# Pool-queue preamble of the indirect row scatter and gather in the second expert layer

A Trainium2 kernel in raw Bass, reviewed for correctness before it was run.

## The reference

~~~python
import numpy as np
import jax
import jax.numpy as jnp
def _softmax(x, axis=-1):
    return jax.nn.softmax(x, axis=axis)
def _gelu(x):
    return jax.nn.gelu(x, approximate=True)
def _silu(x):
    return jax.nn.silu(x)
def _sigmoid(x):
    return jax.nn.sigmoid(x)
def _layernorm(x, axis=-1, eps=1e-05):
    m = jnp.mean(x, axis=axis, keepdims=True)
    v = jnp.var(x, axis=axis, keepdims=True)
    return (x - m) / jnp.sqrt(v + eps)
def _scatter_add(tgt, idx, src, axis=0):
    return tgt.at[idx].add(src)
def _segment_sum(src, seg, n):
    return jax.ops.segment_sum(src, seg, n)
kernel_name = 'mk_xattn_ffn_d2_seqx_r8_54e696'
def setup_inputs(seed: int=0):
    np.random.seed(seed)
    _w = jnp.asarray
    def _rec_inputs():
        import jax
        import jax.numpy as jnp
        _rk = jax.random.key(seed)
        x = -0.0002928 + 1 * jax.random.normal(jax.random.fold_in(_rk, 1), (32, 128, 128), jnp.float32)
        _lenS = 128 - jax.random.randint(jax.random.fold_in(_rk, 7), (32,), 0, max(1, 128 // 4) + 1, jnp.int32)
        _lenS2 = 128 - jax.random.randint(jax.random.fold_in(_rk, 8), (32,), 0, max(1, 128 // 4) + 1, jnp.int32)
        _ctx_1024P = jax.random.normal(jax.random.fold_in(_rk, 11), (32, 16, 128), jnp.float32)
        _ctx_1024c = jax.random.dirichlet(jax.random.fold_in(_rk, 511), 0.3 * jnp.ones((16,), jnp.float32), (32, 128))
        _ctx_1024t = jnp.einsum('bsk,bkd->bsd', _ctx_1024c, _ctx_1024P)
        _ctx_1024t = _ctx_1024t * jax.lax.rsqrt(jnp.mean(jnp.square(_ctx_1024t)) + 1e-12) * 0.953939
        ctx_1024 = -1.39393e-06 + 0.999914 * (_ctx_1024t + 0.3 * jax.random.normal(jax.random.fold_in(_rk, 611), (32, 128, 128), jnp.float32))
        return (x, ctx_1024)
    x, ctx_1024 = _rec_inputs()
    def _L0_xattn_setup():
        import jax, jax.numpy as jnp
        import numpy as np
        D_MODEL = 128
        N_HEAD = 16
        N_D = D_MODEL // N_HEAD
        key = jax.random.key(seed)
        ks = jax.random.split(key, 11)
        B, T, D = (2, 256, D_MODEL)
        s = 1.0 / np.sqrt(D)
        return {'q': jax.random.normal(ks[0], (B, T, D), jnp.float32), 'k': jax.random.normal(ks[1], (B, T, D), jnp.float32), 'v': jax.random.normal(ks[2], (B, T, D), jnp.float32), 'w_q': jax.random.normal(ks[3], (D, D), jnp.float32) * s, 'b_q': jax.random.normal(ks[4], (D,), jnp.float32) * 0.01, 'w_k': jax.random.normal(ks[5], (D, D), jnp.float32) * s, 'b_k': jax.random.normal(ks[6], (D,), jnp.float32) * 0.01, 'w_v': jax.random.normal(ks[7], (D, D), jnp.float32) * s, 'b_v': jax.random.normal(ks[8], (D,), jnp.float32) * 0.01, 'w_o': jax.random.normal(ks[9], (D, D), jnp.float32) * s, 'b_o': jax.random.normal(ks[10], (D,), jnp.float32) * 0.01}
    _L0_xattn_all = _L0_xattn_setup()
    _L0_xattn_in = {k: v for k, v in _L0_xattn_all.items() if k in ('w_q', 'b_q', 'w_k', 'b_k', 'w_v', 'b_v', 'w_o', 'b_o')}
    del _L0_xattn_all
    def _L0_ffn_setup():
        import jax, jax.numpy as jnp
        import numpy as np
        B, S, H, E = (2, 1024, 128, 8)
        SCALE = 0.5
        key = jax.random.key(seed)
        k1, k2 = jax.random.split(key)
        x = jax.random.normal(k1, (B, S, H), dtype=jnp.float32)
        gate_w = jax.random.normal(k2, (E, H), dtype=jnp.float32) * 0.02
        coeff = SCALE * (1.0 + 0.05 * jnp.arange(E, dtype=jnp.float32))
        expert_w = coeff[:, None, None] * jnp.eye(H, dtype=jnp.float32)
        return {'x': x, 'gate_w': gate_w, 'expert_w': expert_w}
    _L0_ffn_all = _L0_ffn_setup()
    _L0_ffn_in = {k: v for k, v in _L0_ffn_all.items() if k in ('gate_w', 'expert_w')}
    del _L0_ffn_all
    def _L1_xattn_setup():
        import jax, jax.numpy as jnp
        import numpy as np
        HIDDEN = 128
        HEADS = 16
        HEAD_DIM = HIDDEN // HEADS
        key = jax.random.key(seed)
        ks = jax.random.split(key, 11)
        B, T, D = (2, 256, HIDDEN)
        s = 1.0 / np.sqrt(D)
        return {'query': jax.random.normal(ks[0], (B, T, D), jnp.float32), 'key': jax.random.normal(ks[1], (B, T, D), jnp.float32), 'value': jax.random.normal(ks[2], (B, T, D), jnp.float32), 'Wq': jax.random.normal(ks[3], (D, D), jnp.float32) * s, 'bq': jnp.zeros((D,), jnp.float32), 'Wk': jax.random.normal(ks[4], (D, D), jnp.float32) * s, 'bk': jnp.zeros((D,), jnp.float32), 'Wv': jax.random.normal(ks[5], (D, D), jnp.float32) * s, 'bv': jnp.zeros((D,), jnp.float32), 'Wo': jax.random.normal(ks[6], (D, D), jnp.float32) * s, 'bo': jnp.zeros((D,), jnp.float32)}
    _L1_xattn_all = _L1_xattn_setup()
    _L1_xattn_in = {k: v for k, v in _L1_xattn_all.items() if k in ('Wq', 'bq', 'Wk', 'bk', 'Wv', 'bv', 'Wo', 'bo')}
    del _L1_xattn_all
    def _L1_ffn_setup():
        import jax, jax.numpy as jnp
        import numpy as np
        NUM_EXPERTS = 8
        TOP_K = 2
        B, T, D, F = (4, 256, 128, 352)
        key = jax.random.key(seed)
        ks = jax.random.split(key, 5)
        return {'x': jax.random.normal(ks[0], (B, T, D), dtype=jnp.float32), 'router_w': jax.random.normal(ks[1], (D, NUM_EXPERTS), dtype=jnp.float32) * 0.02, 'gate_proj': jax.random.normal(ks[2], (NUM_EXPERTS, D, F), dtype=jnp.float32) * 0.02, 'up_proj': jax.random.normal(ks[3], (NUM_EXPERTS, D, F), dtype=jnp.float32) * 0.02, 'down_proj': jax.random.normal(ks[4], (NUM_EXPERTS, F, D), dtype=jnp.float32) * 0.02}
    _L1_ffn_all = _L1_ffn_setup()
    _L1_ffn_in = {k: v for k, v in _L1_ffn_all.items() if k in ('router_w', 'gate_proj', 'up_proj', 'down_proj')}
    del _L1_ffn_all
    return {'x': x, 'ctx_1024': ctx_1024, 'L0_xattn_w_q': _L0_xattn_in['w_q'], 'L0_xattn_b_q': _L0_xattn_in['b_q'], 'L0_xattn_w_k': _L0_xattn_in['w_k'], 'L0_xattn_b_k': _L0_xattn_in['b_k'], 'L0_xattn_w_v': _L0_xattn_in['w_v'], 'L0_xattn_b_v': _L0_xattn_in['b_v'], 'L0_xattn_w_o': _L0_xattn_in['w_o'], 'L0_xattn_b_o': _L0_xattn_in['b_o'], 'L0_ffn_gate_w': _L0_ffn_in['gate_w'], 'L0_ffn_expert_w': _L0_ffn_in['expert_w'], 'L1_xattn_Wq': _L1_xattn_in['Wq'], 'L1_xattn_bq': _L1_xattn_in['bq'], 'L1_xattn_Wk': _L1_xattn_in['Wk'], 'L1_xattn_bk': _L1_xattn_in['bk'], 'L1_xattn_Wv': _L1_xattn_in['Wv'], 'L1_xattn_bv': _L1_xattn_in['bv'], 'L1_xattn_Wo': _L1_xattn_in['Wo'], 'L1_xattn_bo': _L1_xattn_in['bo'], 'L1_ffn_router_w': _L1_ffn_in['router_w'], 'L1_ffn_gate_proj': _L1_ffn_in['gate_proj'], 'L1_ffn_up_proj': _L1_ffn_in['up_proj'], 'L1_ffn_down_proj': _L1_ffn_in['down_proj']}
def reference(x, ctx_1024, L0_xattn_w_q, L0_xattn_b_q, L0_xattn_w_k, L0_xattn_b_k, L0_xattn_w_v, L0_xattn_b_v, L0_xattn_w_o, L0_xattn_b_o, L0_ffn_gate_w, L0_ffn_expert_w, L1_xattn_Wq, L1_xattn_bq, L1_xattn_Wk, L1_xattn_bk, L1_xattn_Wv, L1_xattn_bv, L1_xattn_Wo, L1_xattn_bo, L1_ffn_router_w, L1_ffn_gate_proj, L1_ffn_up_proj, L1_ffn_down_proj):
    import jax
    import jax.numpy as jnp
    def _L0_xattn_ref(q, k, v, w_q, b_q, w_k, b_k, w_v, b_v, w_o, b_o):
        import jax, jax.numpy as jnp
        import numpy as np
        D_MODEL = 128
        N_HEAD = 16
        N_D = D_MODEL // N_HEAD
        B, T, D = q.shape
        H, Dh = (N_HEAD, N_D)
        qp = q @ w_q.T + b_q
        kp = k @ w_k.T + b_k
        vp = v @ w_v.T + b_v
        qh = qp.reshape(B, T, H, Dh).transpose(0, 2, 1, 3)
        kh = kp.reshape(B, T, H, Dh).transpose(0, 2, 1, 3)
        vh = vp.reshape(B, T, H, Dh).transpose(0, 2, 1, 3)
        scale = 1.0 / jnp.sqrt(jnp.asarray(Dh, qh.dtype))
        score = jnp.einsum('bhqd,bhkd->bhqk', qh, kh) * scale
        attn = jax.nn.softmax(score, axis=-1)
        out = jnp.einsum('bhqk,bhkd->bhqd', attn, vh)
        out = out.transpose(0, 2, 1, 3).reshape(B, T, D)
        return out @ w_o.T + b_o
    def _L0_ffn_ref(x, gate_w, expert_w):
        import jax, jax.numpy as jnp
        import numpy as np
        B, S, H, E = (2, 1024, 128, 8)
        SCALE = 0.5
        scores = jnp.einsum('bsh,eh->bse', x, gate_w)
        chosen = jnp.argmax(scores, axis=-1)
        onehot = jax.nn.one_hot(chosen, gate_w.shape[0], dtype=x.dtype)
        expert_out = jnp.einsum('bsh,efh->bsef', x, expert_w)
        return x + jnp.einsum('bsef,bse->bsf', expert_out, onehot)
    def _L1_xattn_ref(query, key, value, Wq, bq, Wk, bk, Wv, bv, Wo, bo):
        import jax, jax.numpy as jnp
        import numpy as np
        HIDDEN = 128
        HEADS = 16
        HEAD_DIM = HIDDEN // HEADS
        B, Tq, D = query.shape
        Tk = key.shape[1]
        H, Hd = (HEADS, HEAD_DIM)
        Q = (query @ Wq + bq).reshape(B, Tq, H, Hd).transpose(0, 2, 1, 3)
        K = (key @ Wk + bk).reshape(B, Tk, H, Hd).transpose(0, 2, 1, 3)
        V = (value @ Wv + bv).reshape(B, Tk, H, Hd).transpose(0, 2, 1, 3)
        scale = jnp.sqrt(jnp.asarray(Hd, Q.dtype))
        scores = jnp.einsum('bhqd,bhkd->bhqk', Q, K) / scale
        causal = jnp.triu(jnp.ones((Tq, Tk), bool), k=1)
        scores = jnp.where(causal[None, None], jnp.asarray(-jnp.inf, scores.dtype), scores)
        attn = jax.nn.softmax(scores, axis=-1)
        out = jnp.einsum('bhqk,bhkd->bhqd', attn, V)
        out = out.transpose(0, 2, 1, 3).reshape(B, Tq, D)
        return out @ Wo + bo
    def _L1_ffn_ref(x, router_w, gate_proj, up_proj, down_proj):
        import jax, jax.numpy as jnp
        import numpy as np
        NUM_EXPERTS = 8
        TOP_K = 2
        B, T, D, F = (4, 256, 128, 352)
        scores = jnp.einsum('btd,de->bte', x, router_w).astype(jnp.float32)
        probs = jax.nn.softmax(scores, axis=-1)
        routing_weights, routing_idx = jax.lax.top_k(probs, TOP_K)
        routing_weights = (routing_weights / jnp.sum(routing_weights, axis=-1, keepdims=True)).astype(x.dtype)
        one_hot = jax.nn.one_hot(routing_idx, NUM_EXPERTS, dtype=x.dtype)
        expert_w = jnp.einsum('btke,btk->bte', one_hot, routing_weights)
        dispatched = jnp.einsum('btd,btke->bted', x, one_hot)
        gate = jnp.einsum('bted,edf->btef', dispatched, gate_proj)
        up = jnp.einsum('bted,edf->btef', dispatched, up_proj)
        acts = jax.nn.silu(gate) * up
        expert_out = jnp.einsum('btef,efd->bted', acts, down_proj)
        return jnp.einsum('bted,bte->btd', expert_out, expert_w)
    x = x + _L0_xattn_ref(_layernorm(x, axis=-1), ctx_1024, ctx_1024, L0_xattn_w_q, L0_xattn_b_q, L0_xattn_w_k, L0_xattn_b_k, L0_xattn_w_v, L0_xattn_b_v, L0_xattn_w_o, L0_xattn_b_o)
    x = x + _L0_ffn_ref(_layernorm(x, axis=-1), L0_ffn_gate_w, L0_ffn_expert_w)
    x = x + _L1_xattn_ref(_layernorm(x, axis=-1), ctx_1024, ctx_1024, L1_xattn_Wq, L1_xattn_bq, L1_xattn_Wk, L1_xattn_bk, L1_xattn_Wv, L1_xattn_bv, L1_xattn_Wo, L1_xattn_bo)
    x = x + _L1_ffn_ref(_layernorm(x, axis=-1), L1_ffn_router_w, L1_ffn_gate_proj, L1_ffn_up_proj, L1_ffn_down_proj)
    return x
_drawn_inputs = setup_inputs
def setup_inputs(seed=0):
    import zlib
    import numpy as np
    out = dict(_drawn_inputs(seed))
    spreads = {'L1_xattn_bq': (0.0, 0.8),
     'L1_xattn_bk': (0.0, 0.8),
     'L1_xattn_bv': (0.0, 0.1),
     'L1_xattn_bo': (0.0, 0.1)}
    factors = {'L0_xattn_b_q': 8.0,
     'L0_xattn_b_k': 8.0,
     'L0_xattn_b_v': 5.698,
     'L0_xattn_b_o': 5.574,
     'L0_ffn_gate_w': 2.702,
     'L1_ffn_router_w': 8.0,
     'L1_ffn_gate_proj': 8.0,
     'L1_ffn_up_proj': 8.0,
     'L1_ffn_down_proj': 8.0}
    for name, (base, spread) in spreads.items():
        noise = np.random.default_rng([zlib.crc32(name.encode()), seed]).standard_normal(out[name].shape)
        drawn = base * np.exp(spread * noise) if base else spread * noise
        out[name] = jnp.asarray(drawn.astype(out[name].dtype))
    for name, factor in factors.items():
        out[name] = (out[name] * factor).astype(out[name].dtype)
    return out
~~~

## The kernel before

This version passed the check below.

Parts that the change does not touch are left out, as marked.

~~~python
from contextlib import ExitStack
import concourse.bass as bass
from concourse import mybir
ALU = mybir.AluOpType
ACT = mybir.ActivationFunctionType
AX_X = mybir.AxisListType.X
F32 = mybir.dt.float32
BF16 = mybir.dt.bfloat16
FP16 = mybir.dt.float16
I32 = mybir.dt.int32
B = 32
T = 128
D = 128
H = 16
DH = D // H
G = 4
NG = B // G
GT = G * T
VW = 3 * DH + 1
Q_PARTS = (0, 0, 0, 1, 1, 2)
K_PARTS = (0, 1, 2, 0, 1, 0)
PROD = DH * len(Q_PARTS)
ROWS = 128
MAX_ROW = ROWS - 2
C4 = 4
NC = H // C4
E = 8
F = 352
FCH = ((0, 128), (128, 128), (256, 96))
SLOTS = 2 * B + E
NEG = -1e30
EPS = 1e-5
# ... lines 33 to 60 left out
FIRST, LAST = Group(0, 0), Group(NG // 2 - 1, 1)
NQ = SLOTS // G
LAST_TILES = Group(NQ // 2 - 1, 1)
def build(nc, a, out):
    ctx = ExitStack()
    in_use = []
    def sem(name):
        in_use.append(nc.alloc_semaphore(name=name))
# ... lines 69 to 73 left out
    def scratch(name, shape, dt):
        return nc.dram_tensor(name, shape, dt, kind="Internal").ap()
    with ctx:
        def sb(name, shape, dt=F32, to=ctx):
            return to.enter_context(nc.sbuf_tensor(name, shape, dt))
        bank = [ctx.enter_context(nc.psum_tensor(f"bank{i}", [128, 512], F32)) for i in range(8)]
# ... lines 80 to 108 left out
        kk = [sb(f"kk{p}", [ROWS, H, GT], BF16) for p in range(2)]
        minus_half, epsilon = sb("minus_half", [128, G]), sb("epsilon", [128, G])
        pool_cell, dve_cell = sb("pool_cell", [128, NC]), sb("dve_cell", [128, 1])
        rank = sb("expert_rank", [128, G, E])
        def prepare():
            loaded, zeroed, ones_set = sem("p_loaded"), sem("p_zeroed"), sem("p_ones")
            turned, kept, made, counted = sem("p_turned"), sem("p_kept"), sem("p_made"), sem("p_counted")
            with ExitStack() as own, nc.Block() as block:
# ... lines 117 to 135 left out
                def _(pool):
# ... lines 137 to 142 left out
                    pool.memset(minus_half[:], -0.5).then_inc(made, 1)
                    pool.memset(epsilon[:], EPS)
                    pool.memset(pool_cell[:], 0.0)
                    for e in range(E):
                        pool.memset(rank[:, :, e], float(E - e))
# ... lines 148 to 188 left out
        def row_rstd(pool, g, ln):
            pool.wait_ge(ln.mv_s, g.n + 1)
            pool.tensor_tensor(ln.veps[g.p][:], ln.mv[g.p][:, :, 1], epsilon[:], ALU.add).then_inc(ln.veps_s, 1)
            pool.wait_ge(ln.veps_s, g.n + 1)
            pool.tensor_tensor(ln.rstd[g.p][:], ln.veps[g.p][:], minus_half[:], ALU.pow).then_inc(ln.rstd_s, 1)
        def row_apply(dve, g, src, ln):
            dve.wait_ge(ln.rstd_s, g.n + 1)
            for t in range(G):
                last = dve.tensor_scalar(ln.xn[g.p][:, t, :], src[:, t, :], ln.mv[g.p][:, t, 0:1],
                                         ln.rstd[g.p][:, t:t + 1], ALU.subtract, ALU.mult)
            last.then_inc(ln.xn_s, 1)
        class Norm:
# ... lines 201 to 208 left out
        def project():
            KEYS = 2
            FILLS = 3
            FILL = SLOTS * D // FILLS
# ... lines 213 to 405 left out
        def attention(l, x_src, x_dst):
# ... lines 407 to 417 left out
            QK_IN, VX_IN = 16 * 2 * len(Q_PARTS), 16 * 2
            with ExitStack() as own, nc.Block() as block:
# ... lines 420 to 622 left out
                def _(dve):
# ... lines 624 to 637 left out
                    def normalise(q):
# ... lines 639 to 646 left out
                        dve.tensor_tensor(o_n[q.p][:].rearrange("q (h d) -> q h d", d=DH), o_sum[q.p][:],
                                          rec[q.p][:].unsqueeze(2).broadcast_to([128, H, DH]), ALU.mult
                                          ).then_inc(norm_s, 1)
                    def add(q):
# ... lines 651 to 695 left out
                def _(pool):
# ... lines 697 to 700 left out
                    def mask(q, c):
                        pool.wait_ge(exp_s, q.m * NC + c + 1)
                        pool.tensor_tensor(pool_cell[:, c:c + 1], epsilon[:, 0:1], epsilon[:, 0:1], ALU.mult)
                        pool.affine_select(out=probs[c][:], in_=probs[c][:], compare_op=ALU.is_ge, fill=0.0, base=0,
                                           pattern=[[0, C4], [1, T]], channel_multiplier=-1).then_inc(masked_s, 1)
# ... lines 706 to 718 left out
        def experts0(x_src, x_dst):
# ... lines 720 to 726 left out
            with ExitStack() as own, nc.Block() as block:
# ... lines 728 to 791 left out
                def _(dve):
# ... lines 793 to 799 left out
                    def route(g):
# ... lines 801 to 806 left out
                        dve.wait_ge(tie_s, g.n + 1)
                        dve.tensor_tensor(ranked[p][:], tie[p][:], rank[:], ALU.mult).then_inc(rank_s, 1)
                        dve.wait_ge(rank_s, g.n + 1)
                        dve.tensor_reduce(best[p][:], ranked[p][:], AX_X, ALU.max).then_inc(best_s, 1)
# ... lines 811 to 814 left out
                    def choose(g, e):
                        dve.wait_ge(hot_ps, g.n * E + e + 1)
                        dve.wait_ge(y_ps, earlier(g.n * E + e - 1))
                        dve.tensor_tensor(chosen[e % 2][:], hot_bank[e % 2][:], xn_t[g.p][:], ALU.mult).then_inc(chosen_s, 1)
                    def add(g):
                        dve.wait_ge(z_ps, g.n + 1)
# ... lines 821 to 1010 left out
                        if not first:
                            store_scores(g.before())
                    load(FIRST)
                    sp.dma_start(router_w[:], a["L1_ffn_router_w"]).then_inc(router_in, 16)
                    body(FIRST, first=True)
                    middle_groups(sp, body)
                    store(LAST)
                    store_scores(LAST.before())
                    store_scores(LAST)
                    for p in range(2):
                        sp.wait_ge(n_out[p], 16 * (NG // 2))
                        sp.wait_ge(sc_out[p], 16 * (NG // 2))
                @block.gpsimd
                def _(pool):
                    all_groups(pool, lambda g: row_rstd(pool, g, ln))
                @block.vector
                def _(dve):
                    def body(g):
                        dve.wait_ge(x_in[g.p], g.turn * 16 + 16)
                        row_stats(dve, g, x_g[g.p], ln)
                        dve.wait_ge(turned, earlier(g.n - 1))
                        dve.wait_ge(n_out[g.p], earlier(g.turn * 16))
                        row_apply(dve, g, x_g[g.p], ln)
                    all_groups(dve, body)
                @block.tensor
                def _(pe):
                    def turn(g):
                        pe.wait_ge(ln.xn_s, g.n + 1)
                        pe.wait_ge(kept, earlier(g.n - 1))
                        for t in range(G):
                            mm = pe.transpose(t_bank[g.p][:, t * T:(t + 1) * T], ln.xn[g.p][:, t, :], ident[:])
                        mm.then_inc(turned, 1)
                    def score(g):
                        pe.wait_ge(kept, g.n + 1)
                        pe.wait_ge(sc_s, earlier(g.n - 1))
                        for t in range(G):
                            mm = pe.matmul(sc_bank[g.p][:, t * E:(t + 1) * E], xn_t[g.p][:, t * T:(t + 1) * T], router_w[:],
                                           start=True, stop=True)
                        mm.then_inc(sc_ps, 1)
                    def body(g):
                        turn(g.after())
                        score(g)
                    pe.wait_ge(router_in, 16)
                    turn(FIRST)
                    body(FIRST)
                    middle_groups(pe, body)
                    score(LAST)
                @block.scalar
                def _(act):
                    def keep_turned(g):
                        act.wait_ge(turned, g.n + 1)
                        act.wait_ge(sc_ps, earlier(g.n - 1))
                        act.copy(xn_t[g.p][:], t_bank[g.p][:]).then_inc(kept, 1)
                    def keep_scores(g):
                        act.wait_ge(sc_ps, g.n + 1)
                        act.wait_ge(sc_out[g.p], earlier(g.turn * 16))
                        act.copy(sc[g.p][:], sc_bank[g.p][:, 0:G * E]).then_inc(sc_s, 1)
                    def body(g):
                        keep_turned(g.after())
                        keep_scores(g)
                    keep_turned(FIRST)
                    body(FIRST)
                    middle_groups(act, body)
                    keep_scores(LAST)
        def place_rows(tile_expert):
            s = lambda name: sem(f"pr_{name}")
            sc_in, small, exp_s, both_s, count_ps, out_s = (
                s(k) for k in ("sc_in", "small", "exp", "both", "count_ps", "out"))
            with ExitStack() as mine, nc.Block() as block:
                new = lambda name, shape, dt=F32: sb(f"pr{name}", shape, dt, mine)
                BE = [128, B, E]
                scores, shifted, probs, left, ranked, pos = (new(k, BE) for k in ("sc", "sh", "pr", "lf", "rk", "ps"))
                hot = [new(f"hot{k}", BE) for k in range(2)]
                both, scan = new("both", BE, BF16), [new(f"scan{i}", BE) for i in range(2)]
                top, total, over, best = (new(k, [128, B]) for k in ("top", "total", "over", "best"))
                high = [new(f"high{k}", [128, B]) for k in range(2)]
                share, place, place_i = new("share", [128, B, 2]), new("place", [128, B, 2]), new("pli", [128, B * 2], I32)
                tiles, first = new("tiles", [128, E]), new("first", [128, E])
                ends = [new(f"ends{i}", [128, E]) for i in range(2)]
                more, passed, expert = new("more", [128, E, B]), new("passed", [128, SLOTS, E]), new("ex", [128, SLOTS])
                before_ps, tile_ps = (bank[i][:, 0:B * E].rearrange("t (b e) -> t b e", e=E) for i in range(2))
                exp_at = 2
                @block.sync
                def _(sp):
                    sp.dma_start(scores[:], scores_d.rearrange("t (b e) -> t b e", e=E)).then_inc(sc_in, 16)
                    sp.wait_ge(out_s, 1)
                    sp.dma_start(share_d, share[:].rearrange("t b k -> t (b k)")).then_inc(sc_in, 16)
                    sp.dma_start(place_d, place_i[:]).then_inc(sc_in, 16)
                    sp.wait_ge(sc_in, 48)
                @block.tensor
                def _(pe):
                    pe.wait_ge(both_s, 1)
                    flat = both[:].rearrange("t b e -> t (b e)")
                    pe.matmul(bank[0][:, 0:B * E], earlier_tokens[:], flat, start=True, stop=True).then_inc(count_ps, 1)
                    pe.matmul(bank[1][:, 0:B * E], all_tokens[:], flat, start=True, stop=True).then_inc(count_ps, 1)
                @block.scalar
                def _(act):
                    act.wait_ge(small, exp_at)
                    act.activation(probs[:], shifted[:], ACT.Exp).then_inc(exp_s, 1)
                @block.vector
                def _(dve):
                    done = [0]
                    def step(ins):
                        ins.then_inc(small, 1)
                        done[0] = done[0] + 1
                        dve.wait_ge(small, done[0])
                    def wide(x):
                        return x[:].unsqueeze(2).broadcast_to(BE)
                    dve.wait_ge(sc_in, 16)
                    step(dve.tensor_reduce(top[:], scores[:], AX_X, ALU.max))
                    step(dve.tensor_tensor(shifted[:], scores[:], wide(top), ALU.subtract))
                    dve.wait_ge(exp_s, 1)
                    step(dve.tensor_reduce(total[:], probs[:], AX_X, ALU.add))
                    step(dve.reciprocal(over[:], total[:]))
                    step(dve.tensor_tensor(shifted[:], probs[:], wide(over), ALU.mult))
                    for k in range(2):
                        from_ = shifted if k == 0 else left
                        step(dve.tensor_reduce(high[k][:], from_[:], AX_X, ALU.max))
                        step(dve.tensor_tensor(ranked[:], from_[:], wide(high[k]), ALU.is_ge))
                        step(dve.tensor_tensor(ranked[:], ranked[:], rank[:, 0:1, :].broadcast_to(BE), ALU.mult))
                        step(dve.tensor_reduce(best[:], ranked[:], AX_X, ALU.max))
                        step(dve.tensor_tensor(hot[k][:], ranked[:], wide(best), ALU.is_equal))
                        if k == 0:
                            step(dve.scalar_tensor_tensor(out=left[:], in0=hot[0][:], scalar=-2.0, in1=shifted[:],
                                                          op0=ALU.mult, op1=ALU.add))
                    dve.tensor_tensor(both[:], hot[0][:], hot[1][:], ALU.add).then_inc(both_s, 1)
                    step(dve.tensor_tensor(total[:], high[0][:], high[1][:], ALU.add))
                    step(dve.reciprocal(over[:], total[:]))
                    for k in range(2):
                        dve.tensor_tensor(share[:, :, k], high[k][:], over[:], ALU.mult)
                    dve.wait_ge(count_ps, 2)
                    step(dve.tensor_copy(scan[0][:], tile_ps))
                    at, reach = 0, 1
                    while reach < B:
                        dve.tensor_copy(scan[1 - at][:, 0:reach, :], scan[at][:, 0:reach, :])
                        step(dve.tensor_tensor(scan[1 - at][:, reach:B, :], scan[at][:, reach:B, :],
                                               scan[at][:, 0:B - reach, :], ALU.add))
                        at, reach = 1 - at, 2 * reach
                    upto = scan[at]
                    count = upto[:, B - 1, :].unsqueeze(2).broadcast_to([128, E, B])
                    edges = tile_no[:, 0:B].unsqueeze(1).broadcast_to([128, E, B])
                    step(dve.scalar_tensor_tensor(out=more[:], in0=edges, scalar=float(T), in1=count,
                                                  op0=ALU.mult, op1=ALU.is_lt))
                    step(dve.tensor_reduce(tiles[:], more[:], AX_X, ALU.add))
                    step(dve.tensor_copy(ends[0][:], tiles[:]))
                    end, reach = 0, 1
                    while reach < E:
                        dve.tensor_copy(ends[1 - end][:, 0:reach], ends[end][:, 0:reach])
                        step(dve.tensor_tensor(ends[1 - end][:, reach:E], ends[end][:, reach:E],
                                               ends[end][:, 0:E - reach], ALU.add))
                        end, reach = 1 - end, 2 * reach
                    last_tile = ends[end]
                    step(dve.tensor_tensor(first[:], last_tile[:], tiles[:], ALU.subtract))
                    step(dve.tensor_scalar(first[:], first[:], float(T), None, ALU.mult))
                    step(dve.tensor_tensor(pos[:], upto[:], tile_ps, ALU.subtract))
                    step(dve.tensor_tensor(pos[:], pos[:], before_ps, ALU.add))
                    step(dve.tensor_tensor(pos[:], pos[:], first[:].unsqueeze(1).broadcast_to(BE), ALU.add))
                    for k in range(2):
                        step(dve.tensor_tensor(ranked[:], hot[k][:], pos[:], ALU.mult))
                        step(dve.tensor_reduce(place[:, :, k], ranked[:], AX_X, ALU.add))
                    dve.tensor_copy(place_i[:], place[:].rearrange("t b k -> t (b k)")).then_inc(out_s, 1)
                    step(dve.tensor_tensor(passed[:], tile_no[:].unsqueeze(2).broadcast_to([128, SLOTS, E]),
                                           last_tile[:].unsqueeze(1).broadcast_to([128, SLOTS, E]), ALU.is_ge))
                    step(dve.tensor_reduce(expert[:], passed[:], AX_X, ALU.add))
                    step(dve.tensor_scalar(expert[:], expert[:], float(E - 1), None, ALU.min))
                    step(dve.tensor_copy(tile_expert[:], expert[:]))
        def load_columns(sp, g, to, src, signal):
            sp.dma_start(to[g.p][:], src[:, bass.ds(g.n * G * 2, G * 2)]).then_inc(signal[g.p], 16)
        def sort_rows(gate_w, up_w, down_w, w_in):
            s = lambda name: sem(f"so_{name}")
            x_in, p_in, moved = ([s(f"{k}{p}") for p in range(2)] for k in ("x_in", "p_in", "moved"))
            with ExitStack() as mine, nc.Block() as block:
                two = lambda name, shape, dt=F32: [sb(f"so{name}{p}", shape, dt, mine) for p in range(2)]
                x_g, place = two("x", [128, G, D]), two("pl", [128, G * 2], I32)
                SENT = 16 * 2 * G
                @block.sync
                def _(sp):
                    def load(g):
                        sp.wait_ge(moved[g.p], earlier(g.turn * SENT))
                        sp.dma_start(x_g[g.p][:], rows(x_norm, g)).then_inc(x_in[g.p], 16)
                        load_columns(sp, g, place, place_d, p_in)
                    all_groups(sp, load)
                @block.scalar
                def _(act):
                    act.dma_start(gate_w[:], a["L1_ffn_gate_proj"].rearrange("e d f -> d e f")).then_inc(w_in, 16)
                    act.dma_start(up_w[:], a["L1_ffn_up_proj"].rearrange("e d f -> d e f")).then_inc(w_in, 16)
                    for f, (f0, fn) in enumerate(FCH):
                        act.dma_start(down_w[0:fn, :, f, :],
                                      a["L1_ffn_down_proj"][:, f0:f0 + fn, :].rearrange("e f d -> f e d")).then_inc(w_in, 16)
                    act.wait_ge(w_in, 16 * (2 + len(FCH)))
                @block.gpsimd
                def _(pool):
                    def move(g):
                        pool.wait_ge(x_in[g.p], g.turn * 16 + 16)
                        pool.wait_ge(p_in[g.p], g.turn * 16 + 16)
                        for t in range(G):
                            for k in range(2):
                                pool.indirect_dma_start(
                                    sorted_in[:], bass.IndirectOffsetOnAxis(ap=place[g.p][:, 2 * t + k:2 * t + k + 1], axis=0),
                                    x_g[g.p][:, t, :], None).then_inc(moved[g.p], 16)
                    all_groups(pool, move)
                    for p in range(2):
                        pool.wait_ge(moved[p], NG // 2 * SENT)
        def run_experts(gate_w, up_w, down_w, w_in, tile_expert):
            s = lambda name: sem(f"ex_{name}")
            x_in, y_out = ([s(f"{k}{p}") for p in range(2)] for k in ("x_in", "y_out"))
            turned, kept, gate_ps, up_ps, silu_s, act_s = (s(k) for k in ("turned", "kept", "gate", "up", "silu", "act"))
            hidden_ps, hidden_s, down_ps, y_s = (s(k) for k in ("hidden_ps", "hidden", "down", "y"))
            with ExitStack() as mine, nc.Block() as block:
                two = lambda name, shape, dt=F32: [sb(f"ex{name}{p}", shape, dt, mine) for p in range(2)]
                x_g, x_t, y_g = two("x", [128, G, D]), two("xt", [128, GT]), two("y", [128, G, D])
                silu, acts = two("si", [128, F]), two("ac", [128, F])
                acts_t = two("at", [128, len(FCH) * T])
                t_bank, gate_bank, up_bank, hidden_bank, y_bank = bank[0], bank[1:3], bank[3:5], bank[5:7], bank[7]
                whole = 2 * T
                rest_rows = FCH[2][1]
                def tiles_of(x, g):
                    return x[bass.ds(g.n * GT, GT)].rearrange("(t p) d -> p t d", p=T)
                def expert_of(eng, q):
                    return eng.value_load(tile_expert[0:1, bass.ds(q.m, 1)], min_val=0, max_val=E - 1)
                @block.sync
                def _(sp):
                    def load(g):
                        sp.wait_ge(turned, earlier(g.n - 1))
                        sp.dma_start(x_g[g.p][:], tiles_of(sorted_in, g)).then_inc(x_in[g.p], 16)
                    def store(g):
                        sp.wait_ge(y_s, g.n + 1)
                        sp.dma_start(tiles_of(sorted_out, g), y_g[g.p][:]).then_inc(y_out[g.p], 16)
                    def body(g):
                        load(g.after().after())
                        store(g)
                    load(FIRST)
                    load(FIRST.after())
                    body(FIRST)
                    with sp.Fori(0, NQ // 2 - 2) as i:
                        body(Group(i, 1))
                        body(Group(i + 1, 0))
                    body(LAST_TILES.before().before())
                    store(LAST_TILES.before())
                    store(LAST_TILES)
                    for p in range(2):
                        sp.wait_ge(y_out[p], 16 * (NQ // 2))
                @block.tensor
                def _(pe):
                    def turn(g):
                        pe.wait_ge(x_in[g.p], g.turn * 16 + 16)
                        pe.wait_ge(kept, earlier(g.n))
                        for t in range(G):
                            mm = pe.transpose(t_bank[:, t * T:(t + 1) * T], x_g[g.p][:, t, :], ident[:])
                        mm.then_inc(turned, 1)
                    def gate_up(q):
                        e = expert_of(pe, q)
                        x = x_t[q.g.p][:, q.b * T:(q.b + 1) * T]
                        if q.b == 0:
                            pe.wait_ge(kept, q.g.n + 1)
                        pe.wait_ge(silu_s, earlier(q.m - 1))
                        pe.matmul(gate_bank[q.p][:, 0:F], x, gate_w[:, bass.ds(e, 1), :].rearrange("d e f -> d (e f)"),
                                  start=True, stop=True).then_inc(gate_ps, 1)
                        pe.wait_ge(act_s, earlier(q.m - 1))
                        pe.matmul(up_bank[q.p][:, 0:F], x, up_w[:, bass.ds(e, 1), :].rearrange("d e f -> d (e f)"),
                                  start=True, stop=True).then_inc(up_ps, 1)
                    def turn_hidden(q):
                        pe.wait_ge(act_s, q.m + 1)
                        pe.wait_ge(hidden_s, earlier(2 * (q.m - 1)))
                        for f, (f0, fn) in enumerate(FCH):
                            mm = pe.transpose(hidden_bank[q.p][0:fn, f * T:(f + 1) * T], acts[q.p][:, f0:f0 + fn], ident[:])
                        mm.then_inc(hidden_ps, 1)
                    def down(q):
                        e = expert_of(pe, q)
                        pe.wait_ge(hidden_s, 2 * (q.m + 1))
                        if q.b == 0:
                            pe.wait_ge(y_s, earlier(q.g.n))
                        for f, (f0, fn) in enumerate(FCH):
                            mm = pe.matmul(y_bank[:, q.b * D:(q.b + 1) * D], acts_t[q.p][0:fn, f * T:(f + 1) * T],
                                           down_w[0:fn, bass.ds(e, 1), f, :].rearrange("f e d -> f (e d)"),
                                           start=(f == 0), stop=(f == len(FCH) - 1))
                        mm.then_inc(down_ps, 1)
                    def body(g, first=False, last=False):
                        for t in range(G):
                            q = Seq(g, t)
                            gate_up(q)
                            if not (first and t < 2):
                                down(q.ahead(-2))
                            if not (first and t < 1):
                                turn_hidden(q.ahead(-1))
                            if t == 1 and not last:
                                turn(g.after())
                    turn(FIRST)
                    body(FIRST, first=True)
                    middle_groups(pe, body, NQ)
                    body(LAST_TILES, last=True)
                    down(Seq(LAST_TILES, G - 2))
                    turn_hidden(Seq(LAST_TILES, G - 1))
                    down(Seq(LAST_TILES, G - 1))
                @block.scalar
                def _(act):
                    def keep_turned(g):
                        act.wait_ge(turned, g.n + 1)
                        act.wait_ge(up_ps, earlier((g.n - 1) * G))
                        act.copy(x_t[g.p][:], t_bank[:]).then_inc(kept, 1)
                    def gate(q):
                        act.wait_ge(gate_ps, q.m + 1)
                        act.wait_ge(act_s, earlier(q.m - 1))
                        act.activation(silu[q.p][:], gate_bank[q.p][:, 0:F], ACT.Silu).then_inc(silu_s, 1)
                    def keep_hidden(q):
                        act.wait_ge(hidden_ps, q.m + 1)
                        act.wait_ge(down_ps, earlier(q.m - 1))
                        act.copy(acts_t[q.p][:, 0:whole], hidden_bank[q.p][:, 0:whole]).then_inc(hidden_s, 1)
                        act.copy(acts_t[q.p][0:rest_rows, whole:whole + T],
                                 hidden_bank[q.p][0:rest_rows, whole:whole + T]).then_inc(hidden_s, 1)
                    def keep_out(g):
                        act.wait_ge(down_ps, (g.n + 1) * G)
                        act.wait_ge(y_out[g.p], earlier(g.turn * 16))
                        act.copy(y_g[g.p][:].rearrange("p t d -> p (t d)"), y_bank[:]).then_inc(y_s, 1)
                    def body(g, first=False, last=False):
                        for t in range(G):
                            q = Seq(g, t)
                            gate(q)
                            if t == 1 and not first:
                                keep_out(g.before())
                            if not (first and t < 1):
                                keep_hidden(q.ahead(-1))
                            if t == 1 and not last:
                                keep_turned(g.after())
                    keep_turned(FIRST)
                    body(FIRST, first=True)
                    middle_groups(act, body, NQ)
                    body(LAST_TILES, last=True)
                    keep_hidden(Seq(LAST_TILES, G - 1))
                    keep_out(LAST_TILES)
                @block.vector
                def _(dve):
                    def activate(q):
                        dve.wait_ge(silu_s, q.m + 1)
                        dve.wait_ge(up_ps, q.m + 1)
                        dve.wait_ge(hidden_ps, earlier(q.m - 1))
                        dve.tensor_tensor(acts[q.p][:], up_bank[q.p][:, 0:F], silu[q.p][:], ALU.mult).then_inc(act_s, 1)
                    def body(g):
                        for t in range(G):
                            activate(Seq(g, t))
                    all_groups(dve, body, NQ)
        def combine(x_src, x_dst):
            s = lambda name: sem(f"co_{name}")
            x_in, p_in, s_in, y_in, x_out = ([s(f"{k}{p}") for p in range(2)] for k in ("x_in", "p_in", "s_in", "y_in", "x_out"))
            first_s, sum_s = s("first"), s("sum")
            with ExitStack() as mine, nc.Block() as block:
                two = lambda name, shape, dt=F32: [sb(f"co{name}{p}", shape, dt, mine) for p in range(2)]
                x_g, place, share = two("x", [128, G, D]), two("pl", [128, G * 2], I32), two("sh", [128, G * 2])
                y_g = two("y", [128, G * 2, D])
                GOT = 16 * 2 * G
                @block.sync
                def _(sp):
                    def load(g):
                        sp.wait_ge(x_out[g.p], earlier(g.turn * 16))
                        sp.dma_start(x_g[g.p][:], rows(x_src, g)).then_inc(x_in[g.p], 16)
                        load_columns(sp, g, place, place_d, p_in)
                        load_columns(sp, g, share, share_d, s_in)
                    def store(g):
                        sp.wait_ge(sum_s, g.n + 1)
                        sp.dma_start(rows(x_dst, g), x_g[g.p][:]).then_inc(x_out[g.p], 16)
                    def body(g):
                        load(g.after())
                        store(g)
                    load(FIRST)
                    body(FIRST)
                    middle_groups(sp, body)
                    store(LAST)
                    for p in range(2):
                        sp.wait_ge(x_out[p], 16 * (NG // 2))
                @block.gpsimd
                def _(pool):
                    def fetch(g):
                        pool.wait_ge(p_in[g.p], g.turn * 16 + 16)
                        pool.wait_ge(sum_s, earlier(g.n - 1))
                        for i in range(2 * G):
                            pool.indirect_dma_start(
                                y_g[g.p][:, i, :], None, sorted_out[:],
                                bass.IndirectOffsetOnAxis(ap=place[g.p][:, i:i + 1], axis=0)).then_inc(y_in[g.p], 16)
                    all_groups(pool, fetch)
                @block.vector
                def _(dve):
                    def add(g):
                        dve.wait_ge(x_in[g.p], g.turn * 16 + 16)
                        dve.wait_ge(s_in[g.p], g.turn * 16 + 16)
                        dve.wait_ge(y_in[g.p], (g.turn + 1) * GOT)
                        for k in range(2):
                            for t in range(G):
                                i = 2 * t + k
                                mm = dve.scalar_tensor_tensor(out=x_g[g.p][:, t, :], in0=y_g[g.p][:, i, :],
                                                              scalar=share[g.p][:, i:i + 1], in1=x_g[g.p][:, t, :],
                                                              op0=ALU.mult, op1=ALU.add)
                            mm.then_inc(first_s if k == 0 else sum_s, 1)
                            if k == 0:
                                dve.wait_ge(first_s, g.n + 1)
                    all_groups(dve, add)
        prepare()
        project()
        attention(0, a["x"], x_attn0)
        experts0(x_attn0, x_ffn0)
        clear_semaphores()
        attention(1, x_ffn0, x_attn1)
        clear_semaphores()
        experts1(x_attn1, out)
INS = ["x", "ctx_1024",
       "L0_xattn_w_q", "L0_xattn_b_q", "L0_xattn_w_k", "L0_xattn_b_k", "L0_xattn_w_v", "L0_xattn_b_v",
       "L0_xattn_w_o", "L0_xattn_b_o", "L0_ffn_gate_w", "L0_ffn_expert_w",
       "L1_xattn_Wq", "L1_xattn_bq", "L1_xattn_Wk", "L1_xattn_bk", "L1_xattn_Wv", "L1_xattn_bv",
       "L1_xattn_Wo", "L1_xattn_bo", "L1_ffn_router_w", "L1_ffn_gate_proj", "L1_ffn_up_proj", "L1_ffn_down_proj"]
def kernel(**inputs):
    import numpy as np
    import concourse.bacc as bacc
    from concourse.bass_utils import run_bass_kernel_spmd
    nc = bacc.Bacc("TRN2", target_bir_lowering=False, num_devices=1)
    arrays, aps = {}, {}
    for name in INS:
        arrays[name] = np.ascontiguousarray(inputs[name])
        aps[name] = nc.dram_tensor(name, arrays[name].shape, mybir.dt.from_np(arrays[name].dtype), kind="ExternalInput").ap()
    out = nc.dram_tensor("out", (B, T, D), F32, kind="ExternalOutput").ap()
    build(nc, aps, out)
    ran = run_bass_kernel_spmd(nc, [arrays], core_ids=[0])
    return ran.results[0]["out"]
~~~

## The change

Before each group's indirect DMAs, the Pool engine now executes a one-column multiply of `epsilon` by itself into a spare cell. It does so once in `move`, which scatters normalised rows into expert order, and once in `fetch`, which gathers the expert outputs. A real engine instruction thus stands between the group's semaphore waits and the descriptors that read `place`, as `mask` in the attention phase already does before `affine_select`. The cell's column alternates with the group's parity, and nothing consumes its value.

~~~diff
--- before.py
+++ after.py
@@ -1202,8 +1202,9 @@
                 def _(pool):
                     def move(g):
                         pool.wait_ge(x_in[g.p], g.turn * 16 + 16)
                         pool.wait_ge(p_in[g.p], g.turn * 16 + 16)
+                        pool.tensor_tensor(pool_cell[:, g.p:g.p + 1], epsilon[:, 0:1], epsilon[:, 0:1], ALU.mult)
                         for t in range(G):
                             for k in range(2):
                                 pool.indirect_dma_start(
                                     sorted_in[:], bass.IndirectOffsetOnAxis(ap=place[g.p][:, 2 * t + k:2 * t + k + 1], axis=0),
@@ -1381,8 +1382,9 @@
                 def _(pool):
                     def fetch(g):
                         pool.wait_ge(p_in[g.p], g.turn * 16 + 16)
                         pool.wait_ge(sum_s, earlier(g.n - 1))
+                        pool.tensor_tensor(pool_cell[:, g.p:g.p + 1], epsilon[:, 0:1], epsilon[:, 0:1], ALU.mult)
                         for i in range(2 * G):
                             pool.indirect_dma_start(
                                 y_g[g.p][:, i, :], None, sorted_out[:],
                                 bass.IndirectOffsetOnAxis(ap=place[g.p][:, i:i + 1], axis=0)).then_inc(y_in[g.p], 16)
~~~

## The check

The check is the build for the chip, then a run in the instruction-level simulator with its race detector on. The run must end, and the outputs must be finite and agree with the reference within bounds. The ways it can end:

A. it passes
B. a data race: two accesses to the same memory (SBUF, PSUM or DRAM) that nothing orders, a PSUM bank conflict among them
C. a semaphore race: a wait that different increments can meet, or an increment or clear that is not ordered with a wait and can change what the wait sees
D. deadlock or hang: instructions wait on each other for ever, whether the build finds the cycle, the simulator stops, or the run times out
E. NaN or inf turns up in an output or on the way
F. wrong values: finite, but they differ from the reference by more than the check allows
G. a read of memory that was never written or still holds another tile's data, or an access out of bounds
H. the build refuses the kernel: no space, an operand or instruction that the hardware rules do not allow, or a check of the builder such as low-precision accumulation
I. the chip stops the program with an error

## The review, before the run

**The new write to `pool_cell`.** The added line writes `pool_cell[:, g.p:g.p + 1]` and carries no `then_inc`. The buffer is `[128, NC]` with NC = 16 / 4 = 4, so columns 0 and 1 are in bounds. `g.p` already indexes Python lists (`x_in[g.p]`), so it is a build-time integer even inside the runtime loop. No visible instruction reads the cell. The other visible writers are the memset in `prepare` and `mask`, both on Pool and in earlier blocks.

**The same column written again.** With NG = 8, each column is written four times per phase, by groups 0, 2, 4, 6 or 1, 3, 5, 7. This write-after-write pair deserves the least trust.

- In `move`, group 2 waits for `x_in[0] >= 32`. SP issues that load only after `moved[0] >= SENT`, where SENT = 16·2·4 = 128. Those 128 counts come from group 0's eight scatters, which Pool issues after group 0's multiply.
- In `fetch`, group 2 waits for `sum_s >= 1` and `p_in[0] >= 32`. The load behind `p_in` waits for `x_out[0] >= 16`, which follows group 0's sum. That sum follows `y_in[0] >= 128`.

Both chains run through DMA completions. In `mask`, by contrast, the chain runs through `affine_select`, a Pool compute instruction that increments `masked_s`. A DMA's completion is weaker evidence that an earlier compute instruction on the issuing engine has finished.

What remains is that both writes are on Pool, in program order, on the same partitions. The Trainium skill's GPSIMD reference says core k always owns partitions 16k to 16k+15 and takes its next instruction only after finishing its share. The hazard that page describes needs a different core's partitions. Here each core overwrites only its own bytes, in order. A detector that demands an explicit semaphore for any same-engine overwrite could still object.

**Reads of `epsilon`.** It is `[128, G]`, filled by `pool.memset(epsilon[:], EPS)` in `prepare`, and already read by `row_rstd` and `mask` in later blocks. Nothing visible writes it afterwards. Both operands are the same column, and concurrent reads are harmless.

**Waits moving to another instruction.** The two waits now precede the multiply rather than the first indirect DMA. If one is attached to the multiply, the DMA must not overtake it. Indirect DMAs on this queue are built by the Pool cores themselves; the Trainium skill's DMA page puts software descriptor generation there, and its PSUM page calls the GpSimd queue strict FIFO. `mask` uses the same wait, multiply, instruction order and passed, though its last instruction is compute.

**Semaphore counts.** No increment or wait is added. `moved[p]` still reaches 4·128 = 512, matching `NG // 2 * SENT`. `y_in[p]` still meets `(g.turn + 1) * GOT`. A column's increments for the next turn cannot start before the previous turn is consumed, as before. `clear_semaphores` has nothing new to cover.

**Deadlock.** The multiply depends only on waits that already gated the DMAs. It adds no edge back to SP or DVE. Contention for the shared SBUF port would cost time only.

**Build rules.** `tensor_tensor` on Pool with SBUF fp32 `[128, 1]` operands is the exact form `mask` uses. It touches no PSUM and takes no new space.

**Numerics and uninitialised reads.** 1e-5 squared is 1e-10, a normal finite fp32 value. The result feeds no output. `place`, `x_g`, `y_g`, `sorted_in` and `sorted_out` have unchanged writers and readers.

**Block boundaries.** The last multiplies of `sort_rows` and the first of `combine` hit the same columns, but `run_experts` lies between them with its own block. Both writers are again Pool.

The remaining doubt is how strictly the race detector treats the two-group overwrite on one engine.

Chances: A 0.71, B 0.20, C 0.02, D 0.02, E 0.01, F 0.01, G 0.01, H 0.01, I 0.01.

Forecast: A.

## The result

The version failed with a data race.

~~~text
RaceCondition: Single-core race (core 0)
WRITE(pool_cell) without proper synchronization with prior op WRITE(pool_cell) which is Pool instruction #549, but this WRITE is only synchronized with Pool instructions through #548.
Prior Instruction I-13031 :  PL TensorTensor wait:S[so_p_in0]>=16 out=[dt.float32@pool_cell_set:[[4, 128], [1, 1]]] in=[dt.float32@epsilon_set:[[4, 128], [1, 1]], dt.float32@epsilon_set:[[4, 128], [1, 1]]] op=AluOpType.mult 
Current Instruction I-13094 :  PL TensorTensor wait:S[so_p_in0]>=R[Pool_tmp_13090] out=[dt.float32@pool_cell_set:[[4, 128], [1, 1]]] in=[dt.float32@epsilon_set:[[4, 128], [1, 1]], dt.float32@epsilon_set:[[4, 128], [1, 1]]] op=AluOpType.mult 
~~~

## The repair

A later version passed the same check. Against the failing version:

~~~diff
--- before.py
+++ after.py
@@ -1177,18 +1177,19 @@
         def load_columns(sp, g, to, src, signal):
             sp.dma_start(to[g.p][:], src[:, bass.ds(g.n * G * 2, G * 2)]).then_inc(signal[g.p], 16)
         def sort_rows(gate_w, up_w, down_w, w_in):
             s = lambda name: sem(f"so_{name}")
             x_in, p_in, moved = ([s(f"{k}{p}") for p in range(2)] for k in ("x_in", "p_in", "moved"))
             with ExitStack() as mine, nc.Block() as block:
                 two = lambda name, shape, dt=F32: [sb(f"so{name}{p}", shape, dt, mine) for p in range(2)]
                 x_g, place = two("x", [128, G, D]), two("pl", [128, G * 2], I32)
                 SENT = 16 * 2 * G
+                begun = s("begun")
                 @block.sync
                 def _(sp):
                     def load(g):
                         sp.wait_ge(moved[g.p], earlier(g.turn * SENT))
                         sp.dma_start(x_g[g.p][:], rows(x_norm, g)).then_inc(x_in[g.p], 16)
                         load_columns(sp, g, place, place_d, p_in)
                     all_groups(sp, load)
                 @block.scalar
                 def _(act):
@@ -1197,19 +1198,21 @@
                     for f, (f0, fn) in enumerate(FCH):
                         act.dma_start(down_w[0:fn, :, f, :],
                                       a["L1_ffn_down_proj"][:, f0:f0 + fn, :].rearrange("e f d -> f e d")).then_inc(w_in, 16)
                     act.wait_ge(w_in, 16 * (2 + len(FCH)))
                 @block.gpsimd
                 def _(pool):
                     def move(g):
                         pool.wait_ge(x_in[g.p], g.turn * 16 + 16)
                         pool.wait_ge(p_in[g.p], g.turn * 16 + 16)
-                        pool.tensor_tensor(pool_cell[:, g.p:g.p + 1], epsilon[:, 0:1], epsilon[:, 0:1], ALU.mult)
+                        pool.wait_ge(begun, earlier(g.n - 1))
+                        pool.tensor_tensor(pool_cell[:, g.p:g.p + 1], epsilon[:, 0:1], epsilon[:, 0:1], ALU.mult
+                                           ).then_inc(begun, 1)
                         for t in range(G):
                             for k in range(2):
                                 pool.indirect_dma_start(
                                     sorted_in[:], bass.IndirectOffsetOnAxis(ap=place[g.p][:, 2 * t + k:2 * t + k + 1], axis=0),
                                     x_g[g.p][:, t, :], None).then_inc(moved[g.p], 16)
                     all_groups(pool, move)
                     for p in range(2):
                         pool.wait_ge(moved[p], NG // 2 * SENT)
         def run_experts(gate_w, up_w, down_w, w_in, tile_expert):
@@ -1347,19 +1350,19 @@
                         dve.wait_ge(hidden_ps, earlier(q.m - 1))
                         dve.tensor_tensor(acts[q.p][:], up_bank[q.p][:, 0:F], silu[q.p][:], ALU.mult).then_inc(act_s, 1)
                     def body(g):
                         for t in range(G):
                             activate(Seq(g, t))
                     all_groups(dve, body, NQ)
         def combine(x_src, x_dst):
             s = lambda name: sem(f"co_{name}")
             x_in, p_in, s_in, y_in, x_out = ([s(f"{k}{p}") for p in range(2)] for k in ("x_in", "p_in", "s_in", "y_in", "x_out"))
-            first_s, sum_s = s("first"), s("sum")
+            first_s, sum_s, begun = s("first"), s("sum"), s("begun")
             with ExitStack() as mine, nc.Block() as block:
                 two = lambda name, shape, dt=F32: [sb(f"co{name}{p}", shape, dt, mine) for p in range(2)]
                 x_g, place, share = two("x", [128, G, D]), two("pl", [128, G * 2], I32), two("sh", [128, G * 2])
                 y_g = two("y", [128, G * 2, D])
                 GOT = 16 * 2 * G
                 @block.sync
                 def _(sp):
                     def load(g):
                         sp.wait_ge(x_out[g.p], earlier(g.turn * 16))
@@ -1377,19 +1380,21 @@
                     middle_groups(sp, body)
                     store(LAST)
                     for p in range(2):
                         sp.wait_ge(x_out[p], 16 * (NG // 2))
                 @block.gpsimd
                 def _(pool):
                     def fetch(g):
                         pool.wait_ge(p_in[g.p], g.turn * 16 + 16)
                         pool.wait_ge(sum_s, earlier(g.n - 1))
-                        pool.tensor_tensor(pool_cell[:, g.p:g.p + 1], epsilon[:, 0:1], epsilon[:, 0:1], ALU.mult)
+                        pool.wait_ge(begun, earlier(g.n - 1))
+                        pool.tensor_tensor(pool_cell[:, g.p:g.p + 1], epsilon[:, 0:1], epsilon[:, 0:1], ALU.mult
+                                           ).then_inc(begun, 1)
                         for i in range(2 * G):
                             pool.indirect_dma_start(
                                 y_g[g.p][:, i, :], None, sorted_out[:],
                                 bass.IndirectOffsetOnAxis(ap=place[g.p][:, i:i + 1], axis=0)).then_inc(y_in[g.p], 16)
                     all_groups(pool, fetch)
                 @block.vector
                 def _(dve):
                     def add(g):
                         dve.wait_ge(x_in[g.p], g.turn * 16 + 16)
~~~

## Which parts matter

Each of these was run through the same check:

- only the part of the repair at lines 1186 to 1186 (from `@block.sync`) of the failing version: failed with a data race, as before
- only the part of the repair at lines 1356 to 1356 (from `first_s, sum_s = s("first"), s("sum")`) of the failing version: failed with a data race, as before
- the repair without its part at lines 1206 to 1206 (from `pool.tensor_tensor(pool_cell[:, g.p:g.p + 1], epsilon[:, 0:1], epsilon`) of the failing version: failed with a data race, as before
- the repair without its part at lines 1386 to 1386 (from `pool.tensor_tensor(pool_cell[:, g.p:g.p + 1], epsilon[:, 0:1], epsilon`) of the failing version: failed with a data race, as before

## Why

**The fault.** The change adds `pool.tensor_tensor(pool_cell[:, g.p:g.p + 1], epsilon[:, 0:1], epsilon[:, 0:1], ALU.mult)` to `move` and to `fetch`, with no `then_inc`. With NG = 32 / 4 = 8 groups and the column chosen by parity, groups 0, 2, 4, 6 write column 0 and groups 1, 3, 5, 7 write column 1. Each group from the third on overwrites the cell of the group two before it. No semaphore says that the earlier multiply has finished.

**How the message arises.** The prior instruction waits for `S[so_p_in0]>=16`. The wait value is `g.turn * 16 + 16`, so this is parity 0, turn 0: group 0 of `move`, Pool instruction #549. The current instruction waits on the same semaphore against a register, so it is a parity-0 multiply in a runtime loop. If that loop has the form shown for SP in `run_experts`, its first parity-0 body is group 2. `all_groups` is left out, so that number is likely and not counted.

The waits before that later multiply lead back to group 0 only through DMAs:

1. `x_in[0]` and `p_in[0]` come from SP's load.
2. That load waits for `moved[0]` to reach a multiple of `SENT` = 128.
3. Those increments are completions of the indirect scatters that Pool issued after group 0's multiply.

The message credits the later write with Pool "only" through #548, the number just before the multiply's. So the completion of a DMA queued behind the multiply did not count as proof that the multiply had finished, and Pool's program order did not count either.

In `mask`, the same multiply is followed by `affine_select` with `.then_inc(masked_s, 1)`, a later Pool compute instruction. That probably supplies the missing evidence there. The lines that wait on `masked_s` are left out, so this is an inference.

**What the repair does.** In both functions the multiply gets `.then_inc(begun, 1)` and is preceded by `pool.wait_ge(begun, earlier(g.n - 1))`. Group n waits for n − 1 increments, and group n − 2, the last writer of its column, supplies the (n − 1)th. Group 2 waits for 1, which is group 0's multiply. The semaphore is on the producing instruction itself, so this is a real completion wait that orders the pair and not just a way to quiet the detector.

**What the partial runs decide.** The declarations of `begun` in `sort_rows` and in `combine`, each alone, failed as before. They only provide a name. The repair without its part in `move` failed, and without its part in `fetch` it also failed. Both places are therefore faulty independently, and each needs its own repair. The message for the `fetch` case is not printed; the same mechanism is the natural reading, since its chain runs through `y_in`, a DMA completion, as well.

**What has nothing to do with it.** The reads of `epsilon`, the scatter and gather offsets, and the counts of `moved` and `y_in` are unchanged by the repair. Overwrites across phases were not the trouble: the repaired version has a fresh `begun` in each phase, adds no ordering between phases, and passes.

**Not settled.** Using eight distinct columns is not run. Dropping the multiplies gives the earlier version, which passed. The increment without its wait is not run. The log does not say which instruction #548 is or by which exact rule the detector credits a DMA.

## On a chip

Probably only the checker objects. Every visible write to `pool_cell` in these two phases stores the same product and no visible line reads it, and the Trainium skill's GPSIMD reference says each Pool core keeps to its own 16 partitions and starts the next instruction only after its own share, so the order of these two writes could not change a result. No chip run is shown.

## The review in hindsight

The review found the exact pair, the two-group overwrite of `pool_cell`, called it the place deserving least trust and gave B 0.20, but forecast A. It even wrote that "A DMA's completion is weaker evidence that an earlier compute instruction on the issuing engine has finished."

The step that went wrong was: "What remains is that both writes are on Pool, in program order, on the same partitions." It took per-core program order as probably enough, while allowing that a detector demanding a semaphore "could still object". Per-core order answers whether the chip is harmed, while the check runs a race detector. That the detector grants program order on one engine was judged likely, not verified.

The visible code argued against that. `row_rstd` puts `pool.wait_ge(ln.veps_s, g.n + 1)` between two Pool instructions on the same partitions, and `step` in `place_rows` increments and waits after most Vector instructions. Asking which `then_inc` proves that group 0's multiply has ended gives none: every later increment in `move` belongs to a DMA. The comparison with `mask` had already isolated that difference.

The closures for counts, deadlock, operands and block boundaries agree with the repaired version passing.

## What to carry to other kernels

When a dummy or spacer instruction is added inside a loop, treat its output as a real buffer: find the next write to the same cell and name the wait or explicit drain that proves the earlier write completed. Here neither program order on Pool nor the completion of a DMA issued behind the instruction satisfied the race detector; an increment on the instruction and a wait before the reuse did. A pattern copied from a place that passes must bring its synchronisation with it. When the same line is added in two phases, check and repair both.
